# A change to a kernel

A Trainium2 kernel in Tile. Each change is traced through the code before it is run; then its result is given, and at the end why.

## The inputs

The reference program's inputs, by name, type and shape:

~~~text
x: float32 [3125, 256]
src: int32 [100000]
dst: int32 [100000]
edge_attr_128: float32 [100000, 128]
edge_weight: float32 [100000]
edge_weight_n2: float32 [100000]
L0_gnn_W1: float32 [256, 256]
L0_gnn_W2: float32 [256, 256]
L1_gnn_Wn: float32 [256, 256]
L1_gnn_bn: float32 [256]
L1_gnn_We: float32 [256, 128]
L1_gnn_be: float32 [256]
L1_gnn_attn: float32 [1, 1, 256]
L2_gnn_gamma: float32 [256]
L2_gnn_beta: float32 [256]
L2_gnn_W_in: float32 [256, 256]
L2_gnn_b_in: float32 [256]
L2_gnn_W_out: float32 [256, 256]
L2_gnn_b_out: float32 [256]
L2_gnn_W_x2i: float32 [512, 512]
L2_gnn_b_x2i: float32 [512]
L2_gnn_W_h2h: float32 [256, 512]
L3_gnn_W_conv: float32 [256, 128]
L3_gnn_b_conv: float32 [128]
L3_gnn_W_lin: float32 [128, 64]
L3_gnn_b_lin: float32 [64]
L3_gnn_W_dec1: float32 [64, 128]
L3_gnn_b_dec1: float32 [128]
L3_gnn_W_dec2: float32 [128, 256]
L3_gnn_b_dec2: float32 [256]
~~~

## The kernel

This version passes the check below. Parts that the changes do not touch are left out, as marked.

~~~python
from contextlib import ExitStack
import concourse.bass as bass
import concourse.tile as tile
from concourse import mybir
from concourse.bass import ds
from concourse._compat import with_exitstack
F32 = mybir.dt.float32
BF = mybir.dt.bfloat16
I32 = mybir.dt.int32
AF = mybir.ActivationFunctionType
OP = mybir.AluOpType
AX = mybir.AxisListType
DVE = mybir.EngineType.DVE
PSUM = bass.MemoryType.PSUM
DATA = mybir.DependencyInfo(mybir.DependencyClass.Sync, mybir.DependencyReason.DATA)
P = 128
PE_ = 125
G = 4
# ... lines 19 to 22 left out
    return bass.AP(tensor=vec.tensor, offset=vec.offset, ap=[[0, parts], [1, vec.shape[0]]])
# ... lines 24 to 26 left out
NBK = 25
FEW = 3
KB = 26
HB = 2 * KB
TB = 2
HP = 64
CH = 16
EC = 784
NCHK = EC // CH
GC = 7 * CH
NT = NBK * NBK * TB
TS = NBK * TB
NG = NBK - 1
# ... lines 40 to 44 left out
def pair(ap, cols):
    p, n = ap.ap[0], ap.ap[1]
    return bass.AP(tensor=ap.tensor, offset=ap.offset, ap=[list(p), list(n), [0, cols // 2], [1, 2]])
def repeat(ap, n):
    p, c = ap.ap[0], ap.ap[1]
    return bass.AP(tensor=ap.tensor, offset=ap.offset, ap=[list(p), [0, n], [2, c[1] // 2], [1, 2]])
def in_pairs(ap):
    return ap.rearrange("p n (c two) -> p n c two", two=2)
@with_exitstack
def tile_gnn(ctx: ExitStack, tc: tile.TileContext, a: dict, out: bass.AP):
    nc = tc.nc
    with tc.tile_pool(name="flags", bufs=1) as flags:
# ... lines 57 to 70 left out
def dense_path(ctx: ExitStack, tc: tile.TileContext, a: dict, out: bass.AP, flag: bass.AP):
    nc = tc.nc
    N, D = 3125, ND
    top = ctx.enter_context(tc.tile_pool(name="top", bufs=1))
# ... lines 75 to 79 left out
    W = CH * P
    iota = top.tile([P, P], F32, name="iota")
    nc.gpsimd.iota(iota, pattern=[[1, P]], base=0, channel_multiplier=0, allow_small_or_imprecise_dtypes=True)
    iota_p = top.tile([P, 1], F32, name="iota_p")
    nc.gpsimd.iota(iota_p, pattern=[[0, 1]], base=0, channel_multiplier=1, allow_small_or_imprecise_dtypes=True)
    ident = top.tile([P, P], F32, name="ident")
    nc.vector.tensor_scalar(ident, iota, iota_p, None, op0=OP.is_equal)
# ... lines 87 to 92 left out
    dinv = top.tile([P, NBK], F32, name="dinv")
# ... lines 94 to 99 left out
    H0 = features([P, NBK, 3, D], BF)
    done = []
    with ExitStack() as st:
        one = st.enter_context(tc.tile_pool(name="b_one", bufs=1))
        two = st.enter_context(tc.tile_pool(name="b_two", bufs=2))
        fdram = st.enter_context(tc.tile_pool(name="b_dram", bufs=1, space=bass.MemoryType.DRAM))
        ps1 = st.enter_context(tc.tile_pool(name="b_ps1", bufs=1, space=PSUM))
        PIECES = [(0, 2 * CH), (2 * CH, GC)] + [(i, i + GC) for i in range(GC, EC, GC)]
        n_d, n_s = [one.tile([P, EC], I32, name=n) for n in ("n_d", "n_s")]
        def load_nodes(c0, c1):
            for q, t, n in ((nc.sync, n_d, "dst"), (nc.scalar, n_s, "src")):
                q.dma_start(t[:, c0:c1], a[n].rearrange("(p c) -> p c", p=P)[:, c0:c1])
        load_nodes(*PIECES[0])
        PC = NT // 5
        pad = one.tile([P, PC, 4], F32, name="pad")
# ... lines 115 to 119 left out
        neg_p = one.tile([P, 1], F32, name="neg_p")
        nc.vector.tensor_scalar(neg_p, iota_p, -1.0, None, op0=OP.mult)
        above = one.tile([P, P], BF, name="above")
        nc.vector.tensor_scalar(above, iota, iota_p, 8192.0, op0=OP.is_ge, op1=OP.mult)
        fixed = ps1.tile([P, 512], F32, name="fixed")
        aside = ps1.tile([P, 512], F32, name="aside")
# ... lines 126 to 132 stand in the diff
        rec = one.tile([P, EC, 4], F32, name="rec")
        slots = one.tile([P, EC], F32, name="slots")
        home = one.tile([P, EC], F32, name="home")
        none = one.tile([P, CH], F32, name="none")
        nc.gpsimd.iota(none, pattern=[[1, CH]], base=0, channel_multiplier=EC, allow_small_or_imprecise_dtypes=True)
        turned, blocks = [], {}
        def prepare(c0, c1):
            n, sl = c1 - c0, slice(c0, c1)
            def temp(name, dt, pool=one):
                return pool.tile([P, GC], dt, name=name)[:, :n]
            f1, f2, nz = temp("f1", F32), temp("f2", F32), temp("nz", F32)
            i1, i2, i3 = temp("i1", I32), temp("i2", I32), temp("i3", I32)
            got = []
            for i, nodes in enumerate((n_d, n_s)):
# ... lines 147 to 150 left out
                nc.vector.scalar_tensor_tensor(f1, i2, -float(NG), v, op0=OP.mult, op1=OP.add)
# ... lines 152 to 155 left out
                nc.vector.tensor_scalar(nz, i1, 0.0, None, op0=OP.is_equal)
                nc.vector.scalar_tensor_tensor(blk, f1, 1.0 - FEW, nz, op0=OP.add, op1=OP.mult)
                nc.vector.tensor_scalar(i3, v, P - 1, None, op0=OP.bitwise_and)
                nc.vector.tensor_tensor(f1, i2, i3, op=OP.subtract)
                nc.vector.tensor_tensor(f1, f1, nz, op=OP.mult)
                nc.vector.tensor_tensor(i1, f1, i3, op=OP.add)
                nc.vector.tensor_scalar(low, i1, 1, None, op0=OP.arith_shift_right)
                nc.vector.tensor_scalar(i3, i1, 1.0, None, op0=OP.add)
                nc.vector.tensor_scalar(up, i3, 2, None, op0=OP.bitwise_and)
# ... lines 165 to 179 stand in the diff
            nc.tensor.transpose(turn[:c1 - c0, 0, :], key[:, c0:c1], ident)
            nc.tensor.transpose(turn[:c1 - c0, 1, :], blocks.pop(c0), ident)
        def keep_rows(c0, c1):
            n = c1 - c0
            k16 = two.tile([P, P], F16, name="k16")
            nc.scalar.activation(k16[:n], turn[:n, 0, :], AF.Copy)
            d16 = two.tile([P, P], BF, name="d16")
            nc.scalar.activation(d16[:n], turn[:n, 1, :], AF.Copy)
            kr = fdram.tile([n, P], F16, name=f"key_row{c0}")
            nc.sync.dma_start(kr, k16[:n])
            dr = fdram.tile([n, P], BF, name=f"db_row{c0}")
            nc.scalar.dma_start(dr, d16[:n])
            turned.append((c0, c1, kr, dr.rearrange("c p -> (c p)")))
# ... lines 193 to 203 stand in the diff
        before = [base0]
        vps = fixed[:, 0:P]
        attn = one.tile([P, KD], F32, name="attn")
        be = one.tile([P, KD], F32, name="be")
        we = one.tile([P, KD, P], F32, name="we")
# ... lines 209 to 212 left out
        def share_of_features():
            kps = aside[:, 0:1]
            for k in range(KD):
                nc.tensor.matmul(vps, attn[:, k:k + 1].to_broadcast([P, P]), we[:, k, :],
                                 start=(k == 0), stop=(k == KD - 1), skip_group_check=True)
            for k in range(KD):
                nc.tensor.matmul(kps, attn[:, k:k + 1].to_broadcast([P, P]), be[:, k:k + 1],
# ... lines 220 to 228 stand in the diff
        def load_input(b):
# ... lines 230 to 239 stand in the diff
        def keep_turned(b):
            xT = two.tile([P, KD, P], F32, name="xT")
            nc.scalar.activation(xT, tp, AF.Copy)
            waiting[b] = xT
        def project_input(b):
            xT = waiting.pop(b)
# ... lines 246 to 284 stand in the diff
        of = {}
        def load_features(k):
            t = two.tile([P, CH, P], F32, name="ea")
            nc.sync.dma_start(t, ea[:, k * CH:(k + 1) * CH, :])
            of[k] = dict(t=t)
        def load_keys(k):
            (c0, _, krow, drow), = [p for p in turned if p[0] <= k * CH < p[1]]
            o = k * CH - c0
            kl, kr = gaps[k % 2]
            nc.sync.dma_start(kl[:CH, :], krow[o:o + CH, :])
            nc.sync.dma_start(kr[CH:, :], row_bcast(krow.rearrange("c p -> (c p)")[o * P:o * P + W], 1))
            dr = two.tile([HB, W], BF, name="dr")
            nc.sync.dma_start(dr, row_bcast(drow[o * P:o * P + W], HB))
            of[k].update(kl=kl, kr=kr, dr=dr)
        def begin(k):
            load_features(k)
# ... lines 301 to 309 stand in the diff
            nc.tensor.matmul(cnt, ident_b[:HB, :HB], before[0][:, None, :].to_broadcast([HB, CH + 1, KB]),
                             start=True, stop=False, skip_group_check=True)
            for c in range(CH):
                nc.tensor.matmul(cnt[:, c + 1:, :], it["by_target"][:, c],
                                 it["by_source"][:, c:c + 1, :].to_broadcast([P, CH - c, KB]),
                                 start=False, stop=(c == CH - 1), skip_group_check=True)
            it["cnt"] = cnt
        def keep_counts(k):
            pre = two.tile([HB, CH + 1, KB], BF, name="pre")
            nc.scalar.activation(pre, of[k]["cnt"], AF.Copy)
            before[0] = pre[:, CH, :]
            of[k]["pre"] = pre
        def compare(k):
            it = of[k]
            it["gap"] = [ps1.tile([P, 4, P], F32, name=f"gap{g}") for g in range(0, CH, 4)]
# ... lines 325 to 330 left out
        def mask(k):
            it = of[k]
            dT = two.tile([HB, W], BF, name="dT")
            away = two.tile([HB, W], BF, name="away")
            nc.scalar.activation(away, it["dr"], AF.Square, bias=neg_p[:HB])
            nc.scalar.activation(dT, away, AF.Relu, scale=-1.0, bias=1.0)
            it["dT"] = dT
        def share(k):
            cs = slice(k * CH, (k + 1) * CH)
            m = two.tile([P, CH, P], F32, name="eam", bufs=1)
            nc.vector.tensor_tensor(m, of[k]["t"], vps[:, None, :].to_broadcast([P, CH, P]), op=OP.mult)
            nc.vector.tensor_reduce(rec[:, cs, 3], m, axis=AX.X, op=OP.add)
        def equal(k):
            it = of[k]
            eq = two.tile([P, CH, P], BF, name="eq")
            for g, gap in enumerate(it["gap"]):
                nc.vector.tensor_scalar(eq[:, 4 * g:4 * g + 4, :], gap, 0.0, None, op0=OP.is_equal)
            it["eq"] = eq
# ... lines 349 to 368 stand in the diff
            r = two.tile([P, CH], F32, name="r")
            nc.vector.scalar_tensor_tensor(r, slots[:, cs], float(NT), home[:, cs], op0=OP.mult, op1=OP.add)
            nc.vector.scalar_tensor_tensor(r, slots[:, cs], float(P), r, op0=OP.is_lt, op1=OP.mult)
            row = two.tile([P, CH], I32, name="row", bufs=4)
            nc.vector.scalar_tensor_tensor(row, none, float(k * CH), r, op0=OP.add, op1=OP.max)
            ready[k] = row
        def scatter(k, c0, c1):
            for c in range(c0, c1):
                i = nc.gpsimd.indirect_dma_start(
                    out=table, out_offset=bass.IndirectOffsetOnAxis(ap=ready[k][:, c:c + 1], axis=0),
                    in_=rec[:, k * CH + c, :], in_offset=None)
                tc.declare_no_dep(i.ins, group="scatter", reason="rows differ")
                for e in empty:
                    tc.add_manual_dep(i.ins, e.ins.name, DATA, reason="it fills a row")
                tc.add_to_no_dep_group("scatter", i.ins)
                done.append(i.ins.name)
        def pause(k):
            tick = two.tile([1, 1], F32, name="tick")
            nc.scalar.activation(tick, of[k]["gap"][-1][:1, 3, P - 1:], AF.Copy)
# ... lines 388 to 394 stand in the diff
            prepare(*PIECES[0])
# ... lines 396 to 422 stand in the diff
            keep_rows(*PIECES[1])
# ... lines 424 to 429 stand in the diff
                                         for j in (k, k - 1, k - 2)]
                if k + 2 < NCHK:
                    begin(k + 2)
                if step[0] is not None:
                    load_input(step[0])
                if k < NCHK:
                    keep_counts(k)
# ... lines 437 to 455 stand in the diff
                if k + 1 < NCHK:
                    mask(k + 1)
                    count(k + 1)
                if k < NCHK:
# ... lines 460 to 473 stand in the diff
                    project_input(step[1])
                if step[0] is not None:
                    turn_input(step[0])
                if k + 1 < NCHK:
                    compare(k + 1)
                    share(k + 1)
                if new:
                    prepare(*new)
# ... lines 482 to 488 stand in the diff
        nc.vector.tensor_reduce(last, slots, axis=AX.X, op=OP.max)
        lt = aside.rearrange("p (n c) -> p n c", c=P)
        nc.tensor.transpose(lt[:1, 0, :], last, ident)
        lm = one.tile([1, 1], F32, name="lm")
        nc.vector.tensor_reduce(lm, lt[:1, 0, :], axis=AX.X, op=OP.max)
        nc.vector.tensor_scalar(flag[:, 0:1], lm, float(P), None, op0=OP.is_ge)
    keep = ctx.enter_context(tc.tile_pool(name="d_keep", bufs=1))
    wk = ctx.enter_context(tc.tile_pool(name="d_wk", bufs=2))
    psT = ctx.enter_context(tc.tile_pool(name="d_psT", bufs=1, space=PSUM))
    psM = ctx.enter_context(tc.tile_pool(name="d_psM", bufs=1, space=PSUM))
    psB = ctx.enter_context(tc.tile_pool(name="d_psB", bufs=3, space=PSUM))
    psA = ctx.enter_context(tc.tile_pool(name="d_psA", bufs=2, space=PSUM))
    psL = ctx.enter_context(tc.tile_pool(name="d_psL", bufs=1, space=PSUM))
# ... lines 502 to 504 left out
    nc.vector.tensor_tensor(up, up, iota_p, op=OP.add)
    nc.vector.tensor_scalar(few, up.to_broadcast([P, P]), float(FEW_ROWS // 2), None, op0=OP.is_le)
    keyd = keep.tile([P, NT, 2], BF, name="keyd")
    keys = keep.tile([P, NT, 2], BF, name="keys")
    x1 = keep.tile([P, NBK, D + 2], F32, name="x")
# ... lines 510 to 513 left out
    stats = keep.tile([P, NBK, 2], F32, name="stats")
# ... lines 515 to 521 left out
    def bias(pool, v, name):
# ... lines 523 to 554 left out
        nc.vector.tensor_tensor(r, src, dst[0], op=OP.subtract)
        nc.scalar.activation(dst[1], r, AF.Copy)
        nc.vector.tensor_tensor(dst[2], r, dst[1], op=OP.subtract)
    oh = ctx.enter_context(tc.tile_pool(name="d_oh", bufs=2))
    def halfslab(name, bufs=2, cols=P):
        t = oh.tile([P, HALF[0] * TB, P], BF, name=name, tag=name, bufs=bufs)
        return t if cols == P else t.rearrange("p t (h c) -> p (t h) c", c=cols)
    until1 = ctx.enter_context(ExitStack())
    q = until1.enter_context(tc.tile_pool(name="d_q", bufs=1)).tile([P, NT], F32, name="q")
    def onehot(k, n, name, cols=P):
        t = halfslab(name, cols=cols)
        nc.vector.tensor_tensor(in_pairs(t[:, :n, :]), repeat(iota_b[:, :cols], n), pair(k, cols), op=OP.is_equal)
        return t
    def half_slabs():
        o = 0
        for n in HALF:
            yield o, n
# ... lines 572 to 590 stand in the diff
        for s in range(NBK):
            for k in range(3):
                nc.tensor.matmul(p[:, :m], slab[:, s, :], parts[:, s, k, :m],
                                 start=(s == 0 and k == 0), stop=(s == NBK - 1 and k == 2))
        return p[:, :m]
    def apply_f32(slab, H, m):
        p = psA.tile([P, 512], F32, name="acc")
        for (o, n), t in zip(half_slabs(), slab):
# ... lines 599 to 612 stand in the diff
        s = halfslab("wo", 4)[:, :NBK, :]
        nc.sync.dma_start(s, slabs[b].rearrange("p (s d) -> p s d", d=P))
        return s
    def load_records(b):
        ts = slice(b * TS, (b + 1) * TS)
        r = wk.tile([P, TS, 4], F32, name="rec_b", bufs=3)
        load = nc.sync.dma_start(r, trows[:, ts, :])
        for name in done:
            tc.add_manual_dep(load.ins, name, DATA, reason="it reads rows of all scatters")
        both = wk.tile([P, TS], I32, name="both")
        nc.vector.tensor_copy(both, r[:, :, 0])
        for k, shift in ((keys, True), (keyd, False)):
            t = wk.tile([P, TS], I32, name="half")
            if shift:
                nc.vector.tensor_scalar(t, both, 8, None, op0=OP.arith_shift_right)
            else:
                nc.vector.tensor_scalar(t, both, HP - 1, None, op0=OP.bitwise_and)
            nc.vector.tensor_copy(k[:, ts, :], t[:, :, None].to_broadcast([P, TS, 2]))
        nc.scalar.activation(q[:, ts], r[:, :, 3], AF.Copy)
    s1p = keep.tile([P, NBK, 3], BF, name="s1p")
    with tc.tile_pool(name="layer0", bufs=1) as pool:
        W2 = weight(pool, a["L0_gnn_W2"], "W2")
        H1 = pool.tile([P, NBK, 3, D], BF, name="H1")
        for b in range(NBK):
            load_records(b)
            slab = halfslab("wo", 4)[:, :NBK, :]
# ... lines 639 to 645 stand in the diff
            nc.scalar.activation(y, p, AF.Relu, scale=dinv[:, b:b + 1])
            p = project(y, W2, D)
            h = wk.tile([P, D], F32, name="tmp2")
            nc.scalar.activation(h, p, AF.Copy, scale=dinv[:, b:b + 1])
            split([H1[:, b, i, :] for i in range(3)], h, [P, D])
        by_tile = keys.rearrange("p (n j) two -> p j n two", j=TB)
        rows_by_tile = rows.rearrange("(s j d) c -> j d s c", s=NBK, j=TB)
        for j in range(TB):
            for d in range(0, NBK, 5):
                p = psT.tile([P, P], BF, name="tp")
                nc.tensor.transpose(p[:5 * NBK, :], by_tile[:, j, d * NBK:(d + 5) * NBK, 0], ident_b)
                y = pool.tile([P, P], BF, name="rowt", bufs=2)
                nc.scalar.activation(y[:5 * NBK], p[:5 * NBK, :], AF.Copy)
# ... lines 659 to 661 left out
        H = features([P, NBK, D + 1], F32)
        nc.gpsimd.memset(H[:, :, D:], 1.0)
        q_by_source = q.rearrange("p (d s j) -> p s j d", d=NBK, j=TB)
        def scores(s):
            look = psL.tile([P, TS, 3], F32, name="look")
            for (o, n), tag in zip(half_slabs(), ("os", "od")):
# ... lines 668 to 671 left out
                for t in range(n * TB):
                    nc.tensor.matmul(look[:, o * TB + t, :], r[:, t, :], s1p[:, s, :], start=True, stop=True,
                                     skip_group_check=True)
# ... lines 675 to 679 left out
        for b in range(NBK):
# ... lines 681 to 689 left out
            nc.vector.tensor_reduce(s1[:, b:b + 1], m, axis=AX.X, op=OP.add)
# ... lines 691 to 693 left out
    def weights_split(dst, tmp, w, n, bufs=1):
        r = tmp.tile([P, 2, n], F32, name="split_r", bufs=bufs)
        hi, lo = r[:, 0, :], r[:, 1, :]
        tw = lambda v: v[:, :, None].to_broadcast([P, n, 2])
        nc.vector.tensor_copy(dst[:, 0], tw(w))
        nc.vector.tensor_tensor(hi, w, dst[:, 0, :, 0], op=OP.subtract)
# ... lines 700 to 710 stand in the diff
        r = wk.tile([P, TS, 4], F32, name="rec_b", bufs=3)
        v = trows if by_target else slot_rows.rearrange("(p d s j) w -> p d s (j w)", p=P, d=NBK, s=NBK)
        if by_target:
            nc.sync.dma_start(r, v[:, b * TS:(b + 1) * TS, :])
        else:
            nc.sync.dma_start(r.rearrange("p (d j) w -> p d (j w)", j=TB), v[:, :, b, :])
        w3 = wk.tile([P, 3, TS, 2], BF, name="w3")
        weights_split(w3, wk, r[:, :, field], TS, 2)
        return w3
    with tc.tile_pool(name="layer1", bufs=2) as pool:
# ... lines 721 to 729 left out
        nc.vector.tensor_reduce(bmax, q_by_target, axis=AX.X, op=OP.max)
# ... lines 731 to 747 left out
                nc.vector.scalar_tensor_tensor(z, z, 0.01, z, op0=OP.mult, op1=OP.max)
                zs.append(z)
            nc.vector.tensor_sub(zs[0], zs[0], zs[1])
            nc.vector.tensor_scalar(flag[:, 1:2], zs[0], SPREAD, None, op0=OP.is_ge)
# ... lines 752 to 758 stand in the diff
            y = wk.tile([P, D], F32, name="tmp")
            nc.scalar.activation(y, p[:, :D], AF.Relu, scale=den[:, b:b + 1])
            nc.vector.tensor_add(x[:, b, :], x[:, b, :], y)
# ... lines 762 to 768 left out
    H3 = late.tile([P, NBK, 3, F0], BF, name="H3")
    with tc.tile_pool(name="layer2", bufs=1) as pool:
        a_in = dram.tile([P, NBK, D + 1], F32, name="a_in")
        G = 2 * D
# ... lines 773 to 784 left out
        swapped = [pool.tile([P, NT, 2], BF, name=n) for n in ("keys_t", "keyd_t")]
        keys_t, keyd_t = swapped
        scl, cr = pool.tile([P, D], F32, name="scl"), pool.tile([P, D], F32, name="cr")
# ... lines 788 to 795 stand in the diff
            def stage(b):
                if b == 0:
                    p = psM.tile([P, 512], F32, name="mm")
# ... lines 799 to 801 left out
                for i in sorted(squares):
                    nc.tensor.matmul(var, ones_f if i else few, squares.pop(i), start=(i == 0), stop=(i == NBK - 1))
                for i in range(2 * b, min(2 * b + 2, NBK)):
                    y = pa.tile([P, D], F32, name="away", bufs=2)
# ... lines 806 to 819 stand in the diff
                    nc.gpsimd.memset(biases, 0.0)
                    at_c = pa.tile([P, 2, KD, 2], F32, name="at_c")
                    nc.gpsimd.memset(at_c, 0.0)
                    for i, n in enumerate(("in", "out")):
                        nc.scalar.dma_start(biases[:, i, :, i], a["L2_gnn_b_" + n].rearrange("(k p) -> p k", p=P))
                        t = load(W_T[i], a[f"W_{n}T"])
                        for k in range(KD):
# ... lines 827 to 830 left out
                            nc.scalar.activation(W_x[i][:, k, :], p, AF.Copy)
                    kept.update(biases=biases, at_c=at_c)
# ... lines 833 to 848 left out
                if b == 19:
# ... lines 850 to 856 left out
                    nc.scalar.activation(u, p[:2, :], AF.Copy)
                    p = psM.tile([P, 512], F32, name="mm")
                    for k in range(KD):
                        nc.tensor.matmul(p, cols[:, 1, k:k + 1].to_broadcast([P, P]), W_h2h[:, k, :],
                                         start=(k == 0), stop=(k == KD - 1))
                    nc.vector.tensor_add(bx, p, bx)
                    for w in W_x + [W_h2h]:
                        for k in range(KD):
# ... lines 865 to 878 stand in the diff
                t = transposed(halves(y[:, :D]) + halves(y[:, D + 2:]) + halves(x[:, b, :]))
                p = psT.tile([P, 4, P], F32, name="tp")
                nc.tensor.transpose(p[:2, 0, :], y[:, D:D + 2], ident)
                r = pb.tile([2, P], F32, name="sums_w", bufs=2)
                nc.scalar.activation(r, p[:2, 0, :], AF.Copy)
# ... lines 884 to 901 left out
    with tc.tile_pool(name="layer3", bufs=1) as pool:
# ... lines 903 to 909 left out
        def write(b):
            for c, p0 in enumerate((0, HP, HP + 1, 1)):
# ... lines 912 to 917 left out
                first = c < FEW
# ... lines 919 to 943 left out
def general_path(ctx: ExitStack, tc: tile.TileContext, a: dict, out: bass.AP):
    nc = tc.nc
    x_in = a["x"]
    N, D = x_in.shape
    E = a["src"].shape[0]
    NB = -(-N // P)
    C = E // PE_
# ... lines 951 to 954 left out
    W = min(4, NCH) * CK
    assert C % W == 0
    NG = (E + NB * (GE - 1)) // GE
    T = NG * G
# ... lines 959 to 962 left out
    keep = ctx.enter_context(tc.tile_pool(name="keep", bufs=1))
    dram = ctx.enter_context(tc.tile_pool(name="dram", bufs=1, space=bass.MemoryType.DRAM))
    iota_row = keep.tile([P, P], F32, name="iota_row")
    nc.gpsimd.iota(iota_row, pattern=[[1, P]], base=0, channel_multiplier=0,
                   allow_small_or_imprecise_dtypes=True)
    iota_p = keep.tile([P, 1], F32, name="iota_p")
    nc.gpsimd.iota(iota_p, pattern=[[0, 1]], base=0, channel_multiplier=1,
                   allow_small_or_imprecise_dtypes=True)
    ident = keep.tile([P, P], F32, name="ident")
    nc.vector.tensor_scalar(ident, iota_row, iota_p, None, op0=OP.is_equal)
    upper = keep.tile([P, P], BF, name="upper")
    nc.vector.tensor_scalar(upper, iota_row, iota_p, None, op0=OP.is_gt)
# ... lines 975 to 979 left out
    nc.vector.tensor_scalar(valid, iota_p, float(LAST), None, op0=OP.is_lt)
    dinv = keep.tile([P, NB], F32, name="dinv")
    S = {}
    for k in ("dst", "src"):
        S[k] = dict(
            rec=keep.tile([P, T, 4], F32, name=f"rec_{k}"),
# ... lines 986 to 989 left out
    with tc.tile_pool(name="srt", bufs=1) as srt, \
            tc.tile_pool(name="edg", bufs=2) as edg, \
            tc.tile_pool(name="psS", bufs=1, space=PSUM) as psS:
# ... lines 993 to 1010 left out
        nc.gpsimd.iota(iota_g, pattern=[[1, NG]], base=0, channel_multiplier=0,
                       allow_small_or_imprecise_dtypes=True)
        def positions(k, key):
# ... lines 1014 to 1021 left out
            oh = srt.tile([PE_, NB, C], BF, name="oh")
# ... lines 1023 to 1031 left out
            before = psS.tile([CK, NCH, NB], F32, name="before")
# ... lines 1033 to 1049 left out
            cur, step = ng_f, 1
            while step < NB:
# ... lines 1052 to 1054 left out
                cur, step = nxt, step * 2
            first = srt.tile([P, NB], F32, name="first")
# ... lines 1057 to 1066 left out
            for h in range(C // W):
                sl = slice(h * W, (h + 1) * W)
                for b in range(NB):
                    pp = psS.tile([PE_, 512], F32, name="pp", bufs=2)
                    nc.tensor.matmul(pp[:, :W], upper[:PE_, :PE_], oh[:, b, sl], start=True, stop=False,
                                     skip_group_check=True)
# ... lines 1073 to 1079 left out
                    else:
                        sel = srt.tile([PE_, W], F32, name="sel", bufs=2)
# ... lines 1082 to 1092 left out
        def records(k, lo_f, idx, score):
            rec = srt.tile([PE_, C, 4], F32, name=f"recs_{k}")
# ... lines 1095 to 1102 left out
        def scatter(k, rec, row):
            done = []
            for c in range(C):
# ... lines 1106 to 1109 left out
                tc.add_manual_dep(i.ins, S[k]["empty"].ins.name, DATA, reason="it fills a row")
# ... lines 1111 to 1114 left out
            for name in done:
                tc.add_manual_dep(load.ins, name, DATA, reason="it reads all rows")
        lo_f, oh, row = positions("src", src_i)
        rec = records("src", lo_f, dst_i, None)
        scatter("src", rec, row)
        lo_f, oh, row = positions("dst", dst_i)
# ... lines 1121 to 1125 left out
        deg = srt.tile([P, NB], F32, name="deg")
        nc.vector.tensor_scalar(deg, deg_ps, 1.0, None, op0=OP.add)
# ... lines 1128 to 1154 left out
        rec = records("dst", lo_f, src_i, q)
        scatter("dst", rec, row)
    big = ctx.enter_context(tc.tile_pool(name="big", bufs=1))
    wk = ctx.enter_context(tc.tile_pool(name="wk", bufs=3))
    gat = ctx.enter_context(tc.tile_pool(name="gat", bufs=4))
# ... lines 1160 to 1172 left out
    def bias(pool, v, name):
# ... lines 1174 to 1177 left out
    stats = big.tile([P, NB, 2], F32, name="stats")
# ... lines 1179 to 1198 left out
    def aggregate(table, s, m, acc, weight_of):
        flat = acc.rearrange("p b m -> p (b m)")
        width = acc.shape[2]
        waiting = []
        def add():
            g, ps = waiting.pop(0)
            r = nc.values_load(s["bki"][0:1, g:g + 1], engines=[DVE], min_val=0, max_val=NB - 1,
                               skip_runtime_bounds_check_because="it counts block ends, of which there are NB - 1")
            o = flat[:, ds(r * width, m)]
            nc.vector.tensor_add(o, o, ps[:, :m])
        for g in range(NG):
            rows = gat.tile([P, G, D + 1], F32, name="rows")
            oh = gat.tile([P, G, P], F32, name="ohs")
            ps = psA.tile([P, 512], F32, name="agg")
            for j in range(G):
                t = g * G + j
                nc.gpsimd.indirect_dma_start(
                    out=rows[:, j, :m], out_offset=None, in_=table,
                    in_offset=bass.IndirectOffsetOnAxis(ap=s["rec"][:, t, 1:2].bitcast(I32), axis=0))
                w = weight_of(t)
                if w is None:
                    nc.vector.tensor_scalar(oh[:, j, :], iota_row, s["rec"][:, t, 0:1], None, op0=OP.is_equal)
                else:
                    nc.vector.tensor_scalar(oh[:, j, :], iota_row, s["rec"][:, t, 0:1], w,
                                            op0=OP.is_equal, op1=OP.mult)
            for j in range(G):
                nc.tensor.matmul(ps[:, :m], oh[:, j, :], rows[:, j, :m], start=(j == 0), stop=(j == G - 1))
            waiting.append((g, ps))
            if len(waiting) > 2:
                add()
        while waiting:
            add()
# ... lines 1231 to 1248 left out
    def two_convolutions(pool):
        W1, W2 = weight(pool, a["L0_gnn_W1"], "W1"), weight(pool, a["L0_gnn_W2"], "W2")
# ... lines 1251 to 1261 left out
    def attention(pool):
        s = S["dst"]
        rec = s["rec"]
# ... lines 1265 to 1285 left out
        NT = -(-T // P)
        dT = pool.tile([P, NT, 2, P], F32, name="dT")
# ... lines 1288 to 1294 left out
        for g in range(NG):
            sums = pool.tile([P, G, P], F32, name="sums", bufs=3)
            for hf in range(2):
# ... lines 1298 to 1303 left out
                sl = sums[:, 2 * hf:2 * hf + 2, :]
# ... lines 1305 to 1327 left out
                oT = pool.tile([P, G, P], F32, name="sums", bufs=3)
# ... lines 1329 to 1403 left out
    def convolution_and_decoder(pool):
        W_conv, b_conv = weight(pool, a["L3_gnn_W_conv"], "W_conv"), bias(pool, a["L3_gnn_b_conv"], "b_conv")
        b_dec2 = bias(pool, a["L3_gnn_b_dec2"], "b_dec2")
        H0, H1 = a["L3_gnn_W_lin"].shape
# ... lines 1408 to 1437 left out
    for n, layer in enumerate((two_convolutions, attention, gated_step, convolution_and_decoder)):
        with tc.tile_pool(name=f"layer{n}", bufs=1) as pool:
            layer(pool)
def laid_out(arrays):
# ... lines 1442 to 1455 left out
    rank, turn = (i - FEW) // NG, (i - FEW) % NG
    few = (i < FEW) | (i >= FEW + P * NG)
    block = np.where(few, 0, 1 + np.where(rank % 2, NG - 1 - turn, turn))
    rank = np.where(few, i % P, rank)
# ... lines 1460 to 1478 left out
~~~

## The check

Each version is built for the chip and then run in the instruction-level simulator with its race detector on. The run must end, and the outputs must be finite and agree with the reference within bounds. A version can fail by a data race, a semaphore race, a deadlock, NaN or inf, wrong values, a read of memory that it has not written, or a refusal by the build. The simulator fills memory that was never written with NaN and refuses most reads of bytes that still belong to an earlier tile. Tile gives a tile its slot at its first write; tiles of one tag take their slots in the order in which the code first writes them, while other ready work may be reordered; a deadlock over slots is found when the kernel is built.

## Change 1, to the kernel above

~~~diff
--- before.py
+++ after.py
@@ -126,7 +126,7 @@
         iota_ps = fixed[:, 128:256]
         turn = fixed[:, 256:512].rearrange("p (n c) -> p n c", c=P)
         nc.scalar.activation(iota_ps, iota, AF.Copy)
-        kd = one.tile([P, 2, EC, 2], BF, name="kd")
+        kd = one.tile([P, EC, 2], BF, name="kd")
         ks = one.tile([P, EC, 2], BF, name="ks")
         kp = one.tile([P, EC, 2], BF, name="kp")
         key = one.tile([P, EC], F32, name="key")
@@ -165,15 +165,14 @@
                 nc.vector.scalar_tensor_tensor(row, up, HP / 2.0, low, op0=OP.mult, op1=OP.add)
                 got += [row, blk, low, up]
             row_d, blk_d, low_d, up_d, row_s, blk_s = got[:6]
-            hb, hb2 = temp("hb", F32, two), temp("hb2", F32)
+            hb = temp("hb", F32, two)
             nc.vector.tensor_scalar(f1, up_d, 0.5, None, op0=OP.mult)
             nc.vector.scalar_tensor_tensor(hb, blk_d, float(TB), f1, op0=OP.mult, op1=OP.add)
-            nc.vector.tensor_scalar(hb2, hb, float(KB), None, op0=OP.subtract)
             nc.vector.scalar_tensor_tensor(f2, blk_d, float(NBK), blk_s, op0=OP.mult, op1=OP.add)
             nc.vector.scalar_tensor_tensor(key[:, sl], f2, float(TB), f1, op0=OP.mult, op1=OP.add)
             nc.vector.tensor_scalar(home[:, sl], key[:, sl], float(P * EC), None, op0=OP.add)
             nc.vector.scalar_tensor_tensor(rec[:, sl, 0], row_s, 256.0, row_d, op0=OP.mult, op1=OP.add)
-            for dst, src in ((kd[:, 0, sl, :], hb), (kd[:, 1, sl, :], hb2), (ks[:, sl, :], blk_s), (kp[:, sl, :], low_d)):
+            for dst, src in ((kd[:, sl, :], hb), (ks[:, sl, :], blk_s), (kp[:, sl, :], low_d)):
                 nc.scalar.activation(dst, src[:, :, None].to_broadcast([P, n, 2]), AF.Copy)
             blocks[c0] = hb
         def turn_keys(c0, c1):
@@ -193,11 +192,12 @@
         gaps = []
         col = one.tile([CH + 1, CH], F32, name="col_of")
         nc.gpsimd.iota(col, pattern=[[1, CH]], base=0, channel_multiplier=-1, allow_small_or_imprecise_dtypes=True)
+        nc.scalar.activation(col, col, AF.Square)
         for i in range(2):
             gl, gr = one.tile([CH + 1, P], F16, name=f"gl{i}"), one.tile([CH + 1, W], F16, name=f"gr{i}")
             nc.gpsimd.memset(gl, -1.0)
-            nc.gpsimd.tensor_scalar(gr.rearrange("k (c p) -> k c p", p=P), col[:, :, None].to_broadcast([CH + 1, CH, P]),
-                                    0.0, None, op0=OP.is_equal)
+            nc.scalar.activation(gr.rearrange("k (c p) -> k c p", p=P), col[:, :, None].to_broadcast([CH + 1, CH, P]),
+                                 AF.Relu, scale=-1.0, bias=1.0)
             gaps.append((gl, gr))
         base0 = one.tile([HB, KB], BF, name="base0")
         nc.gpsimd.memset(base0, 0.0)
@@ -220,9 +220,9 @@
                                  start=(k == 0), stop=(k == KD - 1), skip_group_check=True)
             nc.scalar.activation(kc, kps, AF.Copy)
         def edge_weights(i, n):
-            w = two.tile([P, EC], F32, name="w", bufs=1)
+            w = two.tile([P, EC], F32, name="w")
             nc.scalar.dma_start(w, a[n].rearrange("(p c) -> p c", p=P))
-            nc.scalar.activation(rec[:, :, i], w, AF.Copy)
+            nc.vector.tensor_copy(rec[:, :, i], w)
         W1 = one.tile([P, KD, D], F32, name="W1")
         waiting = {}
         tp, hp = aside[:, :D].rearrange("p (n c) -> p n c", c=P), aside[:, D:2 * D]
@@ -230,10 +230,6 @@
             xb = two.tile([P, D], F32, name="xb")
             nc.sync.dma_start(xb, a["x_rows"][:, b, :])
             waiting[b] = xb
-        def scale_input(b):
-            xs = two.tile([P, D], F32, name="xs")
-            nc.scalar.activation(xs, waiting[b], AF.Copy, scale=dinv[:, b:b + 1])
-            waiting[b] = xs
         def turn_input(b):
             for k in range(KD):
                 nc.tensor.transpose(tp[:, k, :], waiting[b][:, k * P:(k + 1) * P], ident)
@@ -246,39 +242,48 @@
             for k in range(KD):
                 nc.tensor.matmul(hp, xT[:, k, :], W1[:, k, :], start=(k == 0), stop=(k == KD - 1),
                                  skip_group_check=True)
-        def first_part(b):
-            nc.scalar.activation(H0[:, b, 0, :], hp, AF.Copy)
-        def second_part(b):
-            nc.vector.tensor_tensor(hp, hp, H0[:, b, 0, :], op=OP.subtract)
-            nc.scalar.activation(H0[:, b, 1, :], hp, AF.Copy)
-        def third_part(b):
-            nc.vector.tensor_tensor(H0[:, b, 2, :], hp, H0[:, b, 1, :], op=OP.subtract)
-        deg = aside[:HP, 512 - HB:]
-        def half_blocks(cs, name):
-            t = two.tile([P, CH, 2, KB], BF, name=name, bufs=3)
-            for i in range(2):
-                nc.vector.tensor_tensor(in_pairs(t[:, :, i, :]), repeat(iota_ps[:, :KB], CH), pair(kd[:, i, cs, :], KB),
-                                        op=OP.is_equal)
-            return t
+        def whole(b):
+            r = H0[:, b, :2, :].rearrange("p k m -> p (k m)")
+            return bass.AP(tensor=r.tensor, offset=r.offset, ap=[list(v) for v in r.ap]).bitcast(F32)
+        def keep_product(b):
+            nc.scalar.activation(whole(b), hp, AF.Copy)
+        def parts_of(b):
+            v, r = two.tile([P, D], F32, name="xb"), two.tile([P, D], F32, name="xs")
+            nc.vector.tensor_scalar(v, whole(b), dinv[:, b:b + 1], None, op0=OP.mult)
+            nc.scalar.activation(H0[:, b, 0, :], v, AF.Copy)
+            nc.vector.tensor_tensor(r, v, H0[:, b, 0, :], op=OP.subtract)
+            nc.scalar.activation(H0[:, b, 1, :], r, AF.Copy)
+            nc.vector.tensor_tensor(H0[:, b, 2, :], r, H0[:, b, 1, :], op=OP.subtract)
+        place = ps1.tile([P, 512], F32, name="place")
+        look = place[:, :CH * NBK].rearrange("p (n c) -> p n c", c=NBK)
+        deg = place[:, CH * NBK:CH * NBK + 2 * TS]
+        both = one.tile([P, 2 * TS], F32, name="both")
+        nc.vector.memset(both, 0.0)
+        targets = {}
         def count_targets(k):
             cs = slice(k * CH, (k + 1) * CH)
-            od = half_blocks(cs, "odeg")
-            op = two.tile([P, CH, HP], BF, name="op", bufs=3)
+            od = targets.pop(k)
+            op = two.tile([P, CH, HP], BF, name="op")
             nc.vector.tensor_tensor(in_pairs(op), repeat(iota_ps[:, :HP], CH), pair(kp[:, cs, :], HP), op=OP.is_equal)
-            for c in range(CH):
-                nc.tensor.matmul(deg, op[:, c, :], od[:, c], start=(k == 0 and c == 0),
-                                 stop=(k == NCHK - 1 and c == CH - 1), skip_group_check=True)
+            for c in range(0, CH, 2):
+                nc.tensor.matmul(deg, op[:, c:c + 2, :], od[:, c:c + 2, :TS], start=(c == 0), stop=(c == CH - 2),
+                                 skip_group_check=True)
+        def add_targets():
+            nc.vector.tensor_tensor(both, both, deg, op=OP.add)
         def degrees():
-            both = one.tile([HP, HB], F32, name="both")
-            nc.scalar.activation(both, deg, AF.Copy)
-            to = one.tile([HP, P], F32, name="to")
-            nc.vector.tensor_scalar(to, iota[:HP], -float(HP), None, op0=OP.add)
-            nc.vector.tensor_scalar(to, to, iota_p[:HP], None, op0=OP.is_equal)
-            for j, l in enumerate((ident[:HP], to)):
-                nc.tensor.matmul(aside[:, :NBK], l, both[:, j:TB * NBK:TB], start=(j == 0), stop=(j == 1),
-                                 skip_group_check=True)
+            to = one.tile([P, 3, P], F32, name="to")
+            for i in range(3):
+                nc.vector.tensor_scalar(to[:, i, :], iota, -float(HP) * (i - 1), None, op0=OP.add)
+                nc.vector.tensor_scalar(to[:, i, :], to[:, i, :], iota_p, None, op0=OP.is_equal)
+            n = 0
+            for odd in range(2):
+                p0 = slice(odd * HP, (odd + 1) * HP)
+                for j in range(TB):
+                    nc.tensor.matmul(deg[:, :NBK], to[p0, 1 + j - odd, :], both[p0, odd * TS + j:(odd + 1) * TS:TB],
+                                     start=(n == 0), stop=(n == 3), skip_group_check=True)
+                    n += 1
             d = one.tile([P, NBK], F32, name="degs")
-            nc.vector.tensor_scalar(d, aside[:, :NBK], 1.0, None, op0=OP.add)
+            nc.vector.tensor_scalar(d, deg[:, :NBK], 1.0, None, op0=OP.add)
             nc.scalar.activation(d, d, AF.Sqrt)
             nc.vector.reciprocal(dinv, d)
         ea = a["edge_attr_128"].rearrange("(p c) f -> p c f", p=P)
@@ -301,9 +306,11 @@
             load_keys(k)
         def blocks_of(k):
             cs = slice(k * CH, (k + 1) * CH)
-            oh = two.tile([P, CH, KB], BF, name="oh", bufs=3)
-            nc.vector.tensor_tensor(in_pairs(oh), repeat(iota_ps[:, :KB], CH), pair(ks[:, cs, :], KB), op=OP.is_equal)
-            of[k].update(by_target=half_blocks(cs, "ohd"), by_source=oh)
+            for name, key, n in (("by_source", ks, KB), ("by_target", kd, HB)):
+                t = two.tile([P, CH, n], BF, name=name, bufs=3)
+                nc.vector.tensor_tensor(in_pairs(t), repeat(iota_ps[:, :n], CH), pair(key[:, cs, :], n), op=OP.is_equal)
+                of[k][name] = t
+            targets[k] = t
         def count(k):
             it = of[k]
             cnt = ps1.tile([HB, CH + 1, KB], F32, name="cnt")
@@ -349,20 +356,17 @@
         def ranks(k):
             it = of[k]
             it["rank"] = two.tile([P, CH], F32, name="rank")
-            for c in range(CH):
-                nc.scalar.activation(it["eq"][:, c, :], it["eq"][:, c, :], AF.Copy, accum_out=it["rank"][:, c:c + 1])
+            nc.vector.tensor_reduce(it["rank"], it["eq"], axis=AX.X, op=OP.add)
         def place_edges(k):
             it = of[k]
-            look = ps1.tile([P, CH, KB], F32, name="place")
             for c in range(CH):
-                nc.tensor.matmul(look[:, c, :], it["dT"][:, c * P:(c + 1) * P], it["pre"][:, c, :], start=True,
+                nc.tensor.matmul(look[:, c, :], it["dT"][:, c * P:(c + 1) * P], it["pre"][:, c, :NBK], start=True,
                                  stop=True, skip_group_check=True)
-            it["look"] = look
         def send(k):
             cs = slice(k * CH, (k + 1) * CH)
             it = of.pop(k)
-            sel = two.tile([P, CH, KB], F32, name="sel")
-            nc.vector.tensor_tensor(sel, it["look"], it["by_source"], op=OP.mult)
+            sel = two.tile([P, CH, NBK], F32, name="sel")
+            nc.vector.tensor_tensor(sel, look, it["by_source"][:, :, :NBK], op=OP.mult)
             col = two.tile([P, CH], F32, name="col")
             nc.vector.tensor_reduce(col, sel, axis=AX.X, op=OP.add)
             nc.vector.tensor_tensor(slots[:, cs], col, it["rank"], op=OP.add)
@@ -388,7 +392,7 @@
             nc.gpsimd.tensor_copy(two.tile([1, 1], F32, name="tock"), tick)
         ready = {}
         LEFT = 4
-        counted, first = 0, NCHK - NBK - 1
+        first = 18
         with tc.manual_schedule(engines={e.engine for e in (nc.tensor, nc.vector, nc.scalar, nc.sync)}):
             load_share()
             load_features(0)
@@ -396,27 +400,27 @@
             turn_keys(*PIECES[0])
             keep_rows(*PIECES[0])
             load_keys(0)
+            load_features(1)
+            load_keys(1)
+            load_nodes(PIECES[1][0], EC)
             share_of_features()
             blocks_of(0)
             count(0)
-            load_nodes(PIECES[1][0], EC)
-            edge_weights(1, "edge_weight")
             share(0)
-            load_features(1)
-            load_keys(1)
             blocks_of(1)
             mask(0)
             compare(0)
-            edge_weights(2, "edge_weight_n2")
-            nc.scalar.dma_start(W1, a["L0_gnn_W1"].rearrange("(k p) m -> p k m", p=P))
             keep_counts(0)
             equal(0)
             ranks(0)
+            edge_weights(1, "edge_weight")
             place_edges(0)
+            edge_weights(2, "edge_weight_n2")
             mask(1)
             count(1)
             compare(1)
             send(0)
+            nc.scalar.dma_start(W1, a["L0_gnn_W1"].rearrange("(k p) m -> p k m", p=P))
             load_features(2)
             prepare(*PIECES[1])
             turn_keys(*PIECES[1])
@@ -424,6 +428,10 @@
             load_keys(2)
             blocks_of(2)
             share(1)
+            for k in range(3):
+                count_targets(k)
+                if k < 2:
+                    add_targets()
             for k in range(1, NCHK + 1):
                 step = [b if 0 <= b < NBK else None for b in (k - first, k - first - 1, k - first - 2)]
                 new, to_turn, to_keep = [PIECES[j // 3 + 2] if j >= 2 and j % 3 == 2 and j // 3 + 2 < len(PIECES) else None
@@ -437,19 +445,15 @@
                 if k > 1:
                     send(k - 1)
                 if step[2] is not None:
-                    first_part(step[2])
-                    second_part(step[2])
+                    keep_product(step[2])
                 if k < NCHK:
                     equal(k)
-                if step[2] is not None:
-                    third_part(step[2])
+                if k + 1 < NCHK:
+                    add_targets()
                 if step[1] is not None:
                     keep_turned(step[1])
                 if to_keep:
                     keep_rows(*to_keep)
-                if k == first:
-                    assert counted == NCHK
-                    degrees()
                 if k > 1:
                     scatter(k - 2, CH - LEFT, CH)
                 scatter(k - 1, 0, CH - LEFT)
@@ -460,14 +464,9 @@
                     ranks(k)
                 if to_turn:
                     turn_keys(*to_turn)
-                if step[0] is not None:
-                    scale_input(step[0])
                 if k + 2 < NCHK:
                     blocks_of(k + 2)
-                if 1 < k < first:
-                    for j in range(counted, min(NCHK, counted + (1 if new else 3))):
-                        count_targets(j)
-                        counted = j + 1
+                    count_targets(k + 2)
                 if k < NCHK:
                     place_edges(k)
                 if step[1] is not None:
@@ -482,7 +481,9 @@
                 if k + 1 < NCHK:
                     pause(k + 1)
             scatter(NCHK - 1, CH - LEFT, CH)
-        assert step[2] == NBK - 1
+            degrees()
+            for b in range(NBK):
+                parts_of(b)
         nc.vector.tensor_reduce(ends[:, 0:1], rec[:, :, 3], axis=AX.X, op=OP.max)
         nc.vector.tensor_reduce(ends[:, 1:2], rec[:, :, 3], axis=AX.X, op=OP.min)
         last = one.tile([P, 1], F32, name="last")
@@ -572,19 +573,28 @@
             o += n
     def cut(k, b, o, n):
         return k[:, (b * NBK + o) * TB:(b * NBK + o + n) * TB, :]
-    def build_slab(dst, b, o, n, stat, movs, cols, self_loops=False):
+    def build_slab(dst, b, o, n, stat, movs, self_loops=False):
         for g in range(0, n, 4):
             w = min(4, n - g)
             p = psB.tile([P, 4, P], F32, name="slab")
             for i in range(g, g + w):
                 for j in range(TB):
-                    own = slice(0, P) if cols == P else slice(j * cols, (j + 1) * cols)
+                    own = slice(j * HP, (j + 1) * HP)
                     terms = [(stat[:, i * TB + j, :], mov[:, i * TB + j, :]) for mov in movs]
                     if self_loops and o + i == b:
                         terms.append((ident_b, ident_b[:, own]))
                     for m, (l, r) in enumerate(terms):
-                        nc.tensor.matmul(p[:, i - g, own], l, r, start=(m == 0 and (j == 0 or cols < P)),
-                                         stop=(m == len(terms) - 1 and (j == TB - 1 or cols < P)))
+                        nc.tensor.matmul(p[:, i - g, own], l, r, start=(m == 0), stop=(m == len(terms) - 1))
+            nc.scalar.activation(dst[:, g:g + w, :], p[:, :w, :], AF.Copy)
+    def build_turned(dst, n, stats, mov):
+        for g in range(0, n, 4):
+            w = min(4, n - g)
+            p = psB.tile([P, 4, P], F32, name="slab")
+            for i in range(g, g + w):
+                for m, stat in enumerate(stats):
+                    for j in range(TB):
+                        nc.tensor.matmul(p[j * HP:(j + 1) * HP, i - g, :], stat[:, i * TB + j, :], mov[:, i * TB + j, :],
+                                         start=(m == 0), stop=(m == len(stats) - 1))
             nc.scalar.activation(dst[:, g:g + w, :], p[:, :w, :], AF.Copy)
     def apply_parts(slab, parts, m):
         p = psA.tile([P, 512], F32, name="acc")
@@ -599,14 +609,17 @@
             for s in range(n):
                 nc.tensor.matmul(p[:, :m], t[:, s, :], H[:, o + s, :m], start=(o + s == 0), stop=(o + s == NBK - 1))
         return p[:, :m]
-    def weighted_slab(pool, b, stat, mov, w3, cols):
+    def weighted_slab(pool, b, ks, kd, w3, turned=False):
         slab = []
         for o, n in half_slabs():
-            os = onehot(cut(stat, b, o, n), n * TB, "os")
-            od = onehot(cut(mov, b, o, n), n * TB, "od", cols)
-            wo = weighted(od, [w3[:, k, o * TB:(o + n) * TB, :] for k in range(3)], n * TB, cols)
+            os = onehot(cut(ks, b, o, n), n * TB, "os")
+            od = onehot(cut(kd, b, o, n), n * TB, "od", HP)
+            wo = weighted(od, [w3[:, k, o * TB:(o + n) * TB, :] for k in range(3)], n * TB)
             t = pool.tile([P, HALF[0], P], F32, name="slab_f", bufs=3)
-            build_slab(t, b, o, n, os, wo, cols)
+            if turned:
+                build_turned(t, n, wo, os)
+            else:
+                build_slab(t, b, o, n, os, wo)
             slab.append(t)
         return slab
     def load_slab(b):
@@ -639,7 +652,7 @@
             for o, n in half_slabs():
                 os = onehot(cut(keys, b, o, n), n * TB, "os")
                 od = onehot(cut(keyd, b, o, n), n * TB, "od", HP)
-                build_slab(slab[:, o:o + n, :], b, o, n, os, [od], HP, True)
+                build_slab(slab[:, o:o + n, :], b, o, n, os, [od], True)
             nc.sync.dma_start(slabs[b].rearrange("p (s d) -> p s d", d=P), slab)
             p = apply_parts(slab, H0, D)
             y = wk.tile([P, D], F32, name="tmp")
@@ -700,11 +713,11 @@
         nc.vector.tensor_copy(dst[:, 1], tw(hi))
         nc.vector.tensor_tensor(lo, hi, dst[:, 1, :, 0], op=OP.subtract)
         nc.vector.tensor_copy(dst[:, 2], tw(lo))
-    def weighted(oh, w3, n, cols):
+    def weighted(oh, w3, n):
         r = []
         for k in range(3):
-            t = halfslab("wo", 4, cols)
-            nc.vector.tensor_tensor(in_pairs(t[:, :n, :]), in_pairs(oh[:, :n, :]), pair(w3[k], cols), op=OP.mult)
+            t = halfslab("wo", 4, HP)
+            nc.vector.tensor_tensor(in_pairs(t[:, :n, :]), in_pairs(oh[:, :n, :]), pair(w3[k], HP), op=OP.mult)
             r.append(t)
         return r
     def slab_weights(b, field, by_target):
@@ -752,7 +765,7 @@
         for b in range(NBK):
             w3 = wk.tile([P, 3, TS, 2], BF, name="w3")
             weights_split(w3, wk, q[:, b * TS:(b + 1) * TS], TS, 2)
-            slab = weighted_slab(pool, b, keys, keyd, w3, HP)
+            slab = weighted_slab(pool, b, keys, keyd, w3)
             p = apply_f32(slab, H, D + 1)
             nc.vector.tensor_scalar(den[:, b:b + 1], p[:, D:], 1e-37, None, op0=OP.max)
             nc.vector.reciprocal(den[:, b:b + 1], den[:, b:b + 1])
@@ -788,8 +801,8 @@
         bx = bias(pool, a["L2_gnn_b_x2i"], "bx")
         u = pool.tile([2, G], F32, name="u")
         cols = pool.tile([P, 2, KD], F32, name="cols")
-        def aggregate(b, stat, mov, w3, X, cols):
-            return apply_f32(weighted_slab(pool, b, stat, mov, w3, cols), X, D + 1)
+        def aggregate(b, ks, kd, w3, X, turned=False):
+            return apply_f32(weighted_slab(pool, b, ks, kd, w3, turned), X, D + 1)
         with tc.tile_pool(name="layer2a", bufs=1) as pa:
             mean, var = pa.tile([P, D], F32, name="mean"), psL.tile([P, D], F32, name="look")
             squares = {}
@@ -806,14 +819,10 @@
                     nc.gpsimd.tensor_tensor(y, x[:, i, :], mean, op=OP.subtract)
                     nc.scalar.activation(y, y, AF.Square)
                     squares[i] = y
-                if b == 14:
-                    nc.gpsimd.tensor_copy(keys_t.rearrange("p (s d j) two -> p d s (j two)", d=NBK, j=TB),
-                                          keys.rearrange("p (d s j) two -> p d s (j two)", s=NBK, j=TB))
-                if b == 15:
-                    t = keyd_t.rearrange("p (s d j) two -> p j d s two", d=NBK, j=TB)
-                    k = keyd.rearrange("p (d s j) two -> p j d s two", s=NBK, j=TB)
-                    for j in range(TB):
-                        nc.gpsimd.tensor_scalar(t[:, j], k[:, j], float(j * HP), None, op0=OP.add)
+                if 14 <= b < 16:
+                    to, k = ((keys_t, keys), (keyd_t, keyd))[b - 14]
+                    nc.gpsimd.tensor_copy(to.rearrange("p (s d j) two -> p d s (j two)", d=NBK, j=TB),
+                                          k.rearrange("p (d s j) two -> p d s (j two)", s=NBK, j=TB))
                 if b == 16:
                     load(W_x2i, a["L2_gnn_W_x2i"])
                     biases = pa.tile([P, 2, KD, 2], F32, name="biases")
@@ -865,14 +874,14 @@
                             nc.scalar.activation(w[:, k, :], w[:, k, :], AF.Copy, scale=cols[:, 0, k:k + 1])
             kept = {}
             for b in range(NBK):
-                p = aggregate(b, keys, keyd, slab_weights(b, 1, True), x1[:, :, 1:], HP)
+                p = aggregate(b, keys, keyd, slab_weights(b, 1, True), x1[:, :, 1:])
                 y = pa.tile([P, D + 1], F32, name="sums", bufs=2)
                 nc.scalar.activation(y, p, AF.Copy)
                 nc.sync.dma_start(a_in[:, b, :], y)
                 stage(b)
         with tc.tile_pool(name="layer2c", bufs=1) as pb:
             for b in range(NBK):
-                p = aggregate(b, keyd_t, keys_t, slab_weights(b, 2, False), x1, P)
+                p = aggregate(b, keys_t, keyd_t, slab_weights(b, 2, False), x1, True)
                 y = pb.tile([P, 2 * (D + 1)], F32, name="both_in", bufs=2)
                 nc.sync.dma_start(y[:, :D + 1], a_in[:, b, :])
                 nc.scalar.activation(y[:, D + 1:], p, AF.Copy)
~~~

### Trace

1. Hunks in order.
- `kd` becomes [P, 784, 2]; `hb2` goes.
- `col` is squared and `gr` is built by Relu on ScalarE.
- `w` gets 2 slots, copied by VectorE.
- `scale_input` goes.
- `whole`, `keep_product` and `parts_of` are new. PSUM tile `place` holds `look` (columns 0:400) and `deg` (400:500). `both` [P, 100], `count_targets` and `degrees` are rewritten, and `add_targets` is new.
- `blocks_of` makes tags `by_source` [P,16,26] and `by_target` [P,16,52], 3 slots each.
- `ranks` becomes a reduce; `look` and `sel` have 25 columns.
- `first = 18`; the prologue is reordered; loop calls move; `degrees` and `parts_of` follow the loop.
- `build_slab` loses `cols`; `build_turned` is new; callers change; `keyd_t` becomes a plain copy.

2. Space. `b_ps1` holds `fixed`, `aside`, `cnt`, four `gap` tiles and `place`: 8 banks, with `place` at 512 × 4 = 2048 bytes. In SBUF `w` adds 3136 bytes and `to` 1024, while `kd` drops 3136, `odeg` 4992 and `op` 2048. The total falls.

3. `gr`. `col[p, c] = c - p`, so `Relu(1 - col²)` is 1 at c = p and 0 elsewhere. Partition 16 gives all zeros, as `is_equal` did. The iota writes `col` before the Square reads it.

4. One-hot of the target. `hb = 2·blk + up/2` is at most 2·24 + 1 = 49, so a single compare against `iota_ps[:, :52]` equals the two former halves, and `:TS` (50 columns) loses nothing. Each compare has one PSUM input. Can the 3 slots of `by_target` block? Tiles 0, 1 and 2 are written in the prologue. Tile 0 is last read by `count_targets(0)`, which precedes `blocks_of(3)` at k = 1. Tile k+2 is last read by `count(k + 1)` of the next trip. No writer waits on a later reader.

5. Pairing of counts and adds.
- Prologue: count 0, add, count 1, add, count 2.
- k = 1: add (count 2), then count 3.
- k = 20: add (count 21), then count 22.
- k = 46: add (count 47), then count 48.
- k = 47: 48 < 49, so add (count 48).
- k = 48 and 49: neither.

All 49 chunks are added once onto the memset `both`. `kp[:, 32:48]` for chunk 2 comes from `prepare(*PIECES[1])`, which is printed before it.

6. Does sharing a bank spoil `deg`? The eight matmuls of `count_targets` start with `start=(c == 0)` and are all issued before `place_edges(k)`. The Trainium skill, "PSUM — Partial Sum Buffer", states that matmuls complete in program order and that a first matmul clears bits, not data. So columns 400:500 survive the 16 starts of `look`. `send(k - 1)` reads `look` before the next count. Tile serializes VectorE and TensorE accesses to one bank of one tensor. The operands are [P,2,64] (128 columns) and [P,2,50] into [128,100]. The useful blocks are rows 0:64 × columns 0:50 and rows 64:128 × columns 50:100.

7. Values in `degrees`. `to[p, i, col]` is 1 where col = p + 64(i − 1).
- n = 0: partitions 0:64, i = 1, columns 0:50:2, output rows 0:64.
- n = 1: partitions 0:64, i = 2, columns 1:50:2, rows 64:128.
- n = 2: partitions 64:128, i = 0, columns 50:100:2, rows 0:64.
- n = 3: partitions 64:128, i = 1, columns 51:100:2, rows 64:128.

The arithmetic matches the old two-matmul form.

8. Ordering in `degrees`. The line is `nc.tensor.matmul(deg[:, :NBK], to[p0, 1 + j - odd, :], both[p0, ...])`. The Trainium skill, "TensorE: Matmul & The Clock Gate", states that the row tile follows the partition where the operands start, and that matmuls in distinct row groups run concurrently. Matmuls n = 0 and 1 start at partition 0 with K = 64. Matmuls n = 2 and 3 start at partition 64 with K = 64. All four write partitions 0:128, columns 400:425, of the one bank of `place`. What separates n = 1 from n = 2? No instruction stands between them, and Tile gives two TensorE instructions queue order only, which does not cover different row tiles writing one bank. The Trainium skill, "PSUM — Partial Sum Buffer", states that such writes must be synchronized by software and that they collide, with an error from 4 fp32 columns up; here there are 25. The old code kept both matmuls on partitions 0:64. This is a bank conflict, and it is reached on every run right after the loop.

9. `H0`. With `first = 18`, block 0 loads at k = 18 and is kept at k = 20; block 24 is kept at k = 44 ≤ 49, so dropping the assert hides nothing. `keep_product(step[2])` reads `hp` before `project_input(step[1])` rewrites it. `whole(b)` views 2D bf16 values as D fp32 values at offset 3·D·b, which is even. `parts_of` copies them into `v` before part 0 is overwritten. Scaling rows by `dinv` after the product equals scaling before it, and `degrees()` writes `dinv` first. The body of `features` is left out.

10. Prologue. `load_keys(1)` finds piece (0, 32) for column 16. `load_features(2)` needs the `ea` slot freed by `share(0)`, and `load_keys(2)` needs `mask(0)` and `compare(0)`; all three are issued earlier. Fields 1 and 2 of `rec` are copied before the first `scatter` at k = 1. `W1` is loaded long before k = 19. `ranks` sums bf16 flags into an fp32 output. `blk_s` ≤ 24 fits the 25 columns of `sel`.

11. `build_turned`. The output is `p[64j:64j+64, i - g, :]` with a 64-column stationary operand and K = 128, so these are column tiles, not row tiles. The groups j = 0 and j = 1 interleave over m = 0..2, but they lie in quadrants 0–1 and 2–3, so neither start clears the other's bits. Group i ends before group i+1 starts. The result is indexed [64j + d, s], which the removed `+ j * HP` produced before. These matmuls lack `skip_group_check`, and whether the group check accepts the interleaving is not printed.

12. Weighing. Steps 2–7 and 9–10 close on printed lines. Step 11 leaves only an unprinted group check, on which the verdict does not rest. Step 8 is the one fault that the printed lines show: consecutive matmuls from row tiles 0 and 64 accumulate into the same bank with nothing but queue order between them. It comes before any later layer runs. The forecast is that the race detector reports a PSUM bank conflict in `degrees`.

Verdict before the run: it fails with a data race (chance of passing: 27 in 100).

### Result

The version failed with a data race.

~~~text
PsumBankConflict: PSUM bank conflict (core 0): PE WRITE(place_140) and the earlier PE WRITE(place_140) both use PSUM bank 2, partitions 0-31, and nothing orders them: the earlier instruction is PE instruction #4925 and engine PE is only synchronized with PE instructions through #4923. PSUM collision: two Tensor Engine matmuls from different row tiles (stationary operands at SBUF partitions 0 and 64, tiling mode 64x128) write the same PSUM bank quadrant (partitions 0-127 and 0-127) without ordering. The PE array runs different row tiles of one tiling mode concurrently; on trn2 this is NRT error 1004 (PSUM_COLLISION) at 4 or more fp32 columns per matmul and silently wrong sums at 1-2 columns.
Prior Instruction I-8036 :  PE Matmult wait:S[DVE_49]>=1175 out=[dt.float32@place_140_set+400:[[512, 128], [1, 25]]] in=[dt.float32@both_141_set+1:[[100, 64], [2, 25]], dt.float32@to_8028_set+256:[[384, 64], [1, 128]]] start_tensor_calc=False stop_tensor_calc=False tile_size=(64, 128) tile_position=(0, 0) 
Current Instruction I-8037 :  PE Matmult out=[dt.float32@place_140_set+400:[[512, 128], [1, 25]]] in=[dt.float32@both_141_set+6450:[[100, 64], [2, 25]], dt.float32@to_8028_set+24576:[[384, 64], [1, 128]]] start_tensor_calc=False stop_tensor_calc=False tile_size=(64, 128) tile_position=(64, 0) 
~~~

## Trying a fix

Step 8 found this fault. Instructions I-8036 (`both` offset 1) and I-8037 (offset 6450 = 64·100 + 50) are its n = 1 and n = 2. Full-height operands supply one row tile, provided the unwanted quarters of `both` are zeroed first; no second bank is then needed.

~~~diff
--- before.py
+++ after.py
@@ -276,9 +276,10 @@
                 nc.vector.tensor_scalar(to[:, i, :], iota, -float(HP) * (i - 1), None, op0=OP.add)
                 nc.vector.tensor_scalar(to[:, i, :], to[:, i, :], iota_p, None, op0=OP.is_equal)
+            nc.vector.memset(both[:HP, TS:], 0.0)
+            nc.vector.memset(both[HP:, :TS], 0.0)
             n = 0
             for odd in range(2):
-                p0 = slice(odd * HP, (odd + 1) * HP)
                 for j in range(TB):
-                    nc.tensor.matmul(deg[:, :NBK], to[p0, 1 + j - odd, :], both[p0, odd * TS + j:(odd + 1) * TS:TB],
+                    nc.tensor.matmul(deg[:, :NBK], to[:, 1 + j - odd, :], both[:, odd * TS + j:(odd + 1) * TS:TB],
                                      start=(n == 0), stop=(n == 3), skip_group_check=True)
                     n += 1
~~~

All four matmuls now contract over 128 partitions, so no two row tiles meet. The memsets follow the last `add_targets()` and remove only the cross products of unlike edge parity; the shifted planes of `to` still place each useful row as in step 7. No tile, bank or slot is added. The remaining risk is a later fault never reached: the fp32 view of `H0` in `parts_of`, or the values from `build_turned`. Neither shows an error in the printed lines. Chance of passing: 83 in 100.

The patched version passed the check.

The patch cures the fault: all four matmuls now contract over 128 partitions, so the second row tile is gone rather than held back. It gives up the half-height operands in `degrees` and adds two memsets; the rest of the change stays. The run shows no race and values within bounds on the path it takes, but proves no hunk alone, and the patched version was not run on a chip.

## Why change 1 failed

The deciding rule is in the message and in the page on PSUM that step 8 names, which agree: row tiles of one tiling mode run concurrently, and software must order their writes into one bank and quadrant.

The kernel before the change kept both operands on partitions 0:64 (`ident[:HP]`, `to`), a single row tile.

A chip would be harmed too (not run): that page reports error 1004 from 4 fp32 columns per matmul.

The trace in hindsight. Step 8 decided it and holds; the offsets in the message match the operands listed in step 7. One sentence of step 12 is false: steps 4, 9 and 10 do not close on printed lines alone, as listed below.

The doubt of step 11 is settled: the patched version passed the check and keeps `build_turned` with its interleaved groups unchanged. The trace named no second fault, and the run of the patched version showed none.

Steps that rested on left-out lines: 4 and 10 (the bound of 24 on `blk`), 9 (`ND` and the body of `features`), and 10 again (what `compare` reads).

To carry over. When a change slices matmul operands by partition range, list the start partition and the output bank of each matmul that no wait separates from the others. Two row tiles of one tiling mode, such as 0 and 64, writing the same PSUM bank and quadrant need more than queue order.
